# A change to a kernel

A Trainium2 kernel in Tile for eight cores. Each change is traced through the code before it is run; then its result is given, and at the end why.

## The inputs

From the reference program:

~~~python
kernel_name = 'mk_hybrid_d1_jaxref_r8_02353d'
~~~

The reference program's inputs, by name, type and shape, before any split over the cores:

~~~text
L0_attn_a_u: bfloat16 [16, 256, 128]
L0_attn_a_A_log: bfloat16 [64]
L0_attn_a_D: bfloat16 [128]
L0_attn_a_C_re: bfloat16 [128, 64]
L0_attn_a_C_im: bfloat16 [128, 64]
L0_attn_a_log_dt: bfloat16 [128]
L0_attn_b_W_attn: bfloat16 [768, 128]
L0_attn_b_W_proj: bfloat16 [128, 512]
L0_ffn_Wg: bfloat16 [128, 8]
L0_ffn_bg: bfloat16 [8]
L0_ffn_W1: bfloat16 [8, 128, 256]
L0_ffn_b1: bfloat16 [8, 256]
L0_ffn_W2: bfloat16 [8, 256, 128]
L0_ffn_b2: bfloat16 [8, 128]
~~~

## The kernel

This version passes the check below. Parts that the changes do not touch are left out, as marked.

~~~python
import math
import ml_dtypes
import numpy as np
import concourse.bass as bass
import concourse.tile as tile
from concourse import mybir
BF = mybir.dt.bfloat16
F32 = mybir.dt.float32
U32 = mybir.dt.uint32
I32 = mybir.dt.int32
DVE_MASKED = ((0, 0),)
PEAK = 38.0
ACT = mybir.ActivationFunctionType
ALU = mybir.AluOpType
AX = mybir.AxisListType
PE = mybir.EngineType.PE
ENG = mybir.EngineType
bf16 = ml_dtypes.bfloat16
def input_shard_spec():
    return {"L0_attn_a_u": (("core_a", "core_b", "hbm"), None, None)}
def _tables():
    k = np.arange(256)[:, None].astype(np.float64)
# ... lines 23 to 30 left out
    fk = np.tile(fk[None], (4, 1, 1)).reshape(128, 8 * 512)
# ... lines 32 to 45 left out
    py = (p[:, None] == p[None, :] - 16) * (1 - low)[None, :]
# ... lines 47 to 49 left out
def kernel(tc: tile.TileContext, ins: dict, outs: list) -> None:
# ... lines 51 to 58 left out
    with tc.sbuf_pool(name="const", bufs=1) as cp, tc.sbuf_pool(name="work", bufs=1) as wp:
        alog = cp.tile([128, 1], BF, name="alog")
        for h, q in enumerate((nc.scalar, nc.gpsimd)):
            q.dma_start(alog[64 * h:64 * h + 64, :], ins["L0_attn_a_A_log"][:].unsqueeze(1))
        ldt = cp.tile([128, 128], BF, name="ldt")
        nc.sync.dma_start(ldt[:], ins["L0_attn_a_log_dt"][:].partition_broadcast(128))
        nc.scalar.preload_act_table_set("natural_log_exp_and_others")
        xx = cp.tile([128, 2, 2, 128], BF, name="xx")
        nc.sync.dma_start(xx[:].rearrange("p b c m -> p b (c m)"), x_in.rearrange("b (p c) m -> p b (c m)", c=2))
        x = [xx[:, b] for b in range(2)]
        cdup = cp.tile([128, 2, 64], BF, name="cdup")
        nc.scalar.dma_start(cdup[:], ins["L0_attn_a_C_re"][:, :].unsqueeze(1).to_broadcast([128, 2, 64]))
        bfc = cp.tile([128, 704], BF, name="bfc")
# ... lines 72 to 78 left out
        cs = cp.tile([128, 2, 2, 256], BF, name="cs")
        nc.scalar.dma_start(cs[:], cs_d[:, :].rearrange("p (l c k) -> p l c k", l=2, c=2))
        fk = cp.tile([128, 4, 8, 128], BF, name="fk")
        fkv = fk_d[:, :].rearrange("p (c b k) -> p c b k", b=8, c=4)
        nc.sync.dma_start(fk[:, 2:4], fkv[:, 2:4])
        f32c = cp.tile([128, 38], F32, name="f32c")
# ... lines 85 to 90 left out
        dbc = cp.tile([128, 128], BF, name="dbc")
        nc.sync.dma_start(dbc[:], ins["L0_attn_a_D"][:].partition_broadcast(128))
        wa = cp.tile([128, 6, 128], BF, name="wa")
        nc.sync.dma_start(wa[:], ins["L0_attn_b_W_attn"].rearrange("(s o) c -> o s c", o=128))
        wpr = cp.tile([128, 4, 128], BF, name="wpr")
        nc.sync.dma_start(wpr[:], ins["L0_attn_b_W_proj"].rearrange("c (s k) -> c s k", s=4))
        wgr = cp.tile([128, 8], BF, name="wgr")
        nc.sync.dma_start(wgr[:], ins["L0_ffn_Wg"][:, :])
        wgb = cp.tile([128, 8], BF, name="wgb")
        nc.sync.dma_start(wgb[:], ins["L0_ffn_Wg"][127, :].partition_broadcast(128))
        wg = cp.tile([128, 2, 8], BF, name="wg")
        nc.gpsimd.memset(wg[:, 1, :], 0.0)
        nc.sync.dma_start(wg[127:128, 0, :], ins["L0_ffn_bg"][:].unsqueeze(0))
        w1r = cp.tile([128, 8, 256], BF, name="w1r")
        nc.sync.dma_start(w1r[0:127], ins["L0_ffn_W1"][:, 0:127, :].rearrange("e d h -> d e h"))
        w1l = cp.tile([128, 8, 256], BF, name="w1l")
        nc.sync.dma_start(w1l[:], ins["L0_ffn_W1"][:, 127, :].partition_broadcast(128))
        w1 = cp.tile([128, 8, 256], BF, name="w1")
        nc.sync.dma_start(w1[127:128], ins["L0_ffn_b1"][:, :].unsqueeze(0))
        w2 = cp.tile([128, 16, 128], BF, name="w2")
        nc.sync.dma_start(w2[:], ins["L0_ffn_W2"].rearrange("e (c p) d -> p (e c) d", p=128))
        b2 = cp.tile([8, 128], BF, name="b2")
        nc.sync.dma_start(b2[:], ins["L0_ffn_b2"][:, :])
        jv = wp.tile([128, 40], F32, name="jv")
        nc.gpsimd.iota(jv[:, 0:32], [[-8, 32]], base=0, channel_multiplier=0, allow_small_or_imprecise_dtypes=True)
        nc.gpsimd.iota(jv[:, 32:40], [[-1, 8]], base=0, channel_multiplier=0, allow_small_or_imprecise_dtypes=True)
        eps = wp.tile([128, 1], F32, name="eps")
        nc.vector.memset(eps[:], 1e-5)
        warm = wp.tile([128, 512], BF, name="warm")
        nc.vector.memset(warm[:], 0.0)
        unit = wp.tile([128, 512], BF, name="unit")
        nc.gpsimd.memset(unit[:], 1.0)
        kd = wp.tile([128, 8, 4, 32], BF, name="kd")
        nc.vector.memset(kd[:, :, :, 16:32], 0.0)
        vmt = [wp.tile([128, 2, 544], BF, name="vm%d" % b) for b in range(2)]
        vzt = [wp.tile([128, 2, 544], BF, name="vz%d" % b) for b in range(2)]
        vm = [t_[:, :, 0:512].rearrange("p t (j x) -> p t j x", j=4) for t_ in vmt]
        vz = [t_[:, :, 0:512].rearrange("p t (j x) -> p t j x", j=4) for t_ in vzt]
        xnc = {n: wp.tile([128, 2, 128], BF, name=n + "xn") for n in ("m1a", "m1b", "m2a", "m2b")}
        def ln_bn(src, pfx):
            st = wp.tile([128, 2, 6], F32, name=pfx + "st")
            for t in range(2):
                nc.vector.bn_stats(st[:, t, :], src[:, t, :])
            return st
        def ln_aggr(st, pfx):
            mv = wp.tile([128, 2, 2], F32, name=pfx + "mv")
            for t in range(2):
                nc.vector.bn_aggr(mv[:, t, :], st[:, t, :])
            return mv
        def ln_stats(src, pfx):
            return ln_aggr(ln_bn(src, pfx), pfx)
        def ln_rstd(mv, pfx):
            rs = wp.tile([128, 2], F32, name=pfx + "rs")
            nc.scalar.activation(rs[:], mv[:, :, 1], ACT.Ln, bias=eps[:])
            nc.scalar.activation(rs[:], rs[:], ACT.Exp, scale=-0.5)
            return rs
        def after(inst, prev):
            tc.add_manual_dep(inst.ins, prev.ins.name, mybir.DependencyInfo(
                mybir.DependencyClass.NoSync, mybir.DependencyReason.DATA), reason="order")
        half = wp.tile([128, 2, 2], F32, name="half")
        nc.vector.memset(half[:, 0], 0.5)
        nc.vector.memset(half[:, 1], -0.5)
        sd, ri = {}, {}
        def center(src, xn, mv):
            for t in range(2):
                r = nc.vector.tensor_scalar(xn[:, t, 0:127], src[:, t, 0:127], mv[:, t, 0:1], None, ALU.subtract)
            return r
        def spread(mv, xn, pfx, bg):
            sd[pfx] = wp.tile([128, 2], F32, name=pfx + "sd")
            ri[pfx] = wp.tile([128, 2], F32, name=pfx + "ri")
            lv = wp.tile([128, 2], F32, name=pfx + "lv")
            col = xn[:, :, 127:128].rearrange("p t o -> p (t o)")
            if bg:
                nc.vector.tensor_scalar(lv[:], mv[:, :, 1], 1e-5, None, ALU.add)
                r = nc.gpsimd.tensor_tensor(col, lv[:], half[:, 0], ALU.pow)
                after(nc.gpsimd.tensor_tensor(ri[pfx][:], lv[:], half[:, 1], ALU.pow), r)
                nc.gpsimd.tensor_tensor(sd[pfx][:], lv[:], ri[pfx][:], ALU.mult)
            else:
# ... lines 169 to 172 left out
        def pool_rstd(mv, pfx):
            rs = wp.tile([128, 2], F32, name=pfx + "rs")
            nc.vector.tensor_scalar(rs[:], mv[:, :, 1], 1e-5, None, ALU.add)
            nc.gpsimd.tensor_tensor(rs[:], rs[:], half[:, 1], ALU.pow)
            return rs
        def ln_apply(eng, src, dst, mv, rs, m=128, prev=None):
            for t in range(2):
                r = eng.tensor_scalar(dst[:, t, 0:m], src[:, t, 0:m], mv[:, t, 0:1], rs[:, t:t + 1],
                                  ALU.subtract, ALU.mult)
                if prev is not None:
                    after(r, prev)
            return r
        def layernorm(src, dst, pfx, m=128):
            mv = ln_stats(src, pfx)
            ln_apply(nc.vector, src, dst, mv, ln_rstd(mv, pfx), m)
        k1 = wp.tile([128, 4, 128], BF, name="k1")
        x1 = [wp.tile([128, 2, 128], F32, name="x1_%d" % b) for b in range(2)]
        xta1 = wp.tile([128, 256], BF, name="m1axt")
        wpz = wp.tile([128, 2, 4, 128], BF, name="wpz")
        wat = wp.tile([128, 6, 128], BF, name="wat")
        wpt = wp.tile([128, 4, 128], BF, name="wpt")
        with tc.psum_pool(name="ps_k", bufs=1) as pk, tc.manual_schedule(engines={PE, ENG.DVE, ENG.Activation, ENG.Pool}):
            kf = pk.tile([128, 4, 128], F32, name="kf")
            def heat(n):
                for i in range(4 * n):
                    nc.tensor.matmul(kf[:, i % 4], lhsT=warm[:, 0:128], rhs=warm[:, 0:128], start=True, stop=True)
            heat(8)
            nega = wp.tile([128, 1], F32, name="nega")
            dtg = wp.tile([128, 16, 4], F32, name="dtg")
# ... lines 202 to 206 left out
            ar1 = wp.tile([128, 64, 32], F32, name="ar1")
            ar2 = wp.tile([128, 64, 8], F32, name="ar2")
            dtf = dtg[:].rearrange("p g m -> p (g m)").unsqueeze(2)
            e1 = wp.tile([128, 16, 128], BF, name="e1")
            e2 = wp.tile([128, 64, 8], BF, name="e2")
            e2c = wp.tile([128, 16, 4, 8], BF, name="e2c")
            u = wp.tile([128, 2, 2, 128], BF, name="u")
            def ar1_part(eng, q):
                s = slice(16 * q, 16 * q + 16)
                eng.tensor_tensor(ar1[:, s, :], dtf[:, s].to_broadcast([128, 16, 32]),
                                  jv[:, 0:32].unsqueeze(1).to_broadcast([128, 16, 32]), ALU.mult)
            def e1_part(q):
                nc.scalar.activation(e1[:].rearrange("p g x -> p (g x)")[:, 512 * q:512 * q + 512],
                                     ar1[:, 16 * q:16 * q + 16, :].rearrange("p s a -> p (s a)"), ACT.Exp, scale=nega[:])
# ... lines 221 to 231 left out
            ct0 = pk.tile([128, 128], BF, name="tpw")
            nc.tensor.transpose(ct0[:], cdup[:].rearrange("p h n -> p (h n)"), ident)
            heat(8)
            cts = wp.tile([128, 16, 4], BF, name="cts")
# ... lines 236 to 246 left out
            ub = wp.tile([128, 2, 4, 128], BF, name="ub")
            def fwd(b):
                up = pk.tile([128, 4, 128], F32, name="up%d" % b)
                for c in range(4):
                    for lc in range(2):
                        nc.tensor.matmul(up[:, c], lhsT=cs[:, lc, c // 2, (c % 2)::2],
                                         rhs=u[:, b, lc, :], start=(lc == 0), stop=(lc == 1))
                nc.scalar.copy(ub[:, b], up[:])
            for h in range(2):
                ps = slice(64 * h, 64 * h + 64)
                kp = pk.tile([128, 16, 4, 8], F32, name="kp", bufs=2)
# ... lines 258 to 269 left out
            wgd = wp.tile([128, 8], F32, name="wgd")
            pa = [wp.tile([128, 4, 128], BF, name="pa%d" % b) for b in range(2)]
            pb = [wp.tile([128, 4, 128], BF, name="pb%d" % b) for b in range(2)]
            yy = [wp.tile([128, 4, 128], BF, name="yy%d" % b) for b in range(2)]
            dbw = wp.tile([128, 128], F32, name="dbw")
            nc.vector.tensor_scalar(dbw[:], dbc[:], 1.0 / 256, None, ALU.mult)
            kfc = [pk.tile([128, 128], F32, name="kp", bufs=2) for _ in range(2)]
# ... lines 277 to 289 left out
            wps = pk.tile([128, 4, 128], F32, name="up0")
            wpv = wps[:].rearrange("p a b -> p (a b)").bitcast(BF)
            wps2 = pk.tile([128, 4, 128], BF, name="tpw")
# ... lines 293 to 300 left out
            def conv(b, yp):
                for lc in range(2):
                    nc.tensor.matmul(yp[:, lc], lhsT=ident, rhs=x[b][:, lc, :], start=True, stop=False)
                    for c in range(4):
                        nc.tensor.matmul(yp[:, lc], lhsT=cs[:, c % 2, c // 2, lc::2], rhs=yy[b][:, c],
                                         start=False, stop=(c == 3))
                return yp
            for b in range(2):
# ... lines 309 to 318 left out
                    center(yps[0], xnc["m1a"], mva)
                    spread(mva, xnc["m1a"], "m1a", False)
                    heat(2)
                    for t in range(2):
                        nc.tensor.transpose(wps2[:, t, :], xnc["m1a"][:, t, :], ident)
                    nc.scalar.copy(xta1[:].rearrange("p (m t) -> p t m", t=2), wps2[:, 0:2])
                    nc.scalar.copy(x1[0][:], yps[0][:])
                    nc.vector.tensor_tensor(pb[b][:, 0:2], ub[:, b, 0:2], k1[:, 2:4], ALU.mult)
                    nc.vector.tensor_tensor(yy[b][:, 0:2], pa[b][:, 0:2], pa[b][:, 2:4], ALU.subtract)
                    nc.vector.tensor_tensor(yy[b][:, 2:4], pb[b][:, 0:2], pb[b][:, 2:4], ALU.add)
                if b == 0:
                    yps.append(conv(b, pk.tile([128, 2, 128], F32, name="yp0")))
            nc.gpsimd.tensor_tensor(wgd[0:127], wgr[0:127], wgb[0:127], ALU.subtract)
            nc.gpsimd.tensor_copy(wg[0:127, 0, :], wgd[0:127])
            nc.gpsimd.tensor_tensor(wg[0:127, 1, :], wgd[0:127], wg[0:127, 0, :], ALU.subtract)
            for e in range(0, 8, 2):
                nc.gpsimd.tensor_tensor(w1[0:127, e:e + 2], w1r[0:127, e:e + 2], w1l[0:127, e:e + 2], ALU.subtract)
        every = [wp.tile([128, 8, 256], BF, name="every%d" % b) for b in range(2)]
        mine = [wp.tile([128, 2, 128], BF, name="mine%d" % b) for b in range(2)]
        x2 = [wp.tile([128, 2, 128], F32, name="x2_%d" % b) for b in range(2)]
        x3 = [wp.tile([128, 2, 128], F32, name="x3_%d" % b) for b in range(2)]
        scale = 1.0 / math.sqrt(8.0)
        with tc.psum_pool(name="ps", bufs=1, reuse_waits="tile") as pp, tc.manual_schedule(engines={PE}):
            def bank(name, shape=(128, 512), dt=F32, tag="a"):
                return pp.tile(list(shape), dt, tag=tag, name=name, bufs=2 if tag == "a" else 1)
            def big(name, shape):
                return pp.tile(list(shape), F32, tag="st", name=name, bufs=2)
            def heat2(n):
                if "heat" not in res:
                    res["heat"] = big("heat", (128, 2, 512))
                hb = res["heat"]
                for i in range(n):
                    nc.tensor.matmul(hb[:, i % 2], lhsT=warm[:, 0:128], rhs=warm[:], start=True, stop=True)
            def prime(acc):
                nc.tensor.matmul(acc[:].rearrange("p t m -> p (t m)"), lhsT=warm[:, 0:128], rhs=warm[:, 0:256], start=True,
                                 stop=True, skip_group_check=True)
            applied = {}
            res = {}
            tail = []
            def ln_transpose(src, pfx, bg, xn=None, mv=None, split=False, hot=0):
                mv = mv or ln_stats(src, pfx)
                if xn is not None:
                    if bg:
                        spread(mv, xn, pfx, bg)
                    if pfx == "m1b":
                        nm = wp.tile([128, 2], F32, name="m1bnm")
                        nc.vector.tensor_scalar(nm[:], mv[:, :, 0], -1.0, None, ALU.mult)
                        for t in range(2):
                            nc.scalar.activation(xn[:, t, 0:127], src[:, t, 0:127], ACT.Identity, bias=nm[:, t:t + 1])
                        yield
                    else:
                        applied[pfx] = center(src, xn, mv)
                    if not bg:
                        spread(mv, xn, pfx, bg)
                else:
                    xn = wp.tile([128, 2, 128], BF, name=pfx + "xn")
                    rs = pool_rstd(mv, pfx) if bg else ln_rstd(mv, pfx)
                    if split:
                        yield
                    applied[pfx] = ln_apply(nc.vector, src, xn, mv, rs, prev=applied["m1bed"] if pfx == "at0" else None)
                    if pfx == "at0":
                        after(nc.vector.tensor_copy(x2[0][:], src[:]), applied[pfx])
                if hot:
                    heat2(hot)
                for i in range(3 * bg):
                    if pfx == "m2a":
                        hb = bank("hz")
                        nc.tensor.matmul(hb[:], lhsT=warm[:, 0:128], rhs=warm[:], start=True, stop=True)
                    yield
                xt = wp.tile([128, 256], BF, name=pfx + "xt")
                tp = bank(pfx + "tp", (128, 2, 128), BF)
                for t in range(2):
                    nc.tensor.transpose(tp[:, t, :], xn[:, t, :], ident)
                if pfx == "m2b":
                    heat2(2)
                dst = xt[:].rearrange("p (m t) -> p t m", t=2)
                if bg or pfx == "at0":
                    applied[pfx + "xt"] = nc.vector.tensor_copy(dst, tp[:])
                else:
                    nc.scalar.copy(dst, tp[:])
                yield
                return xt
            def moe(xs, xo, pfx, bg, alt=False):
                if pfx == "m1a":
                    xt = xta1
                    yield
                else:
                    xt = yield from ln_transpose(xs, pfx, bg, xnc[pfx], hot=4 if pfx == "m2b" else 0)
                hs, ts, ys = {}, {}, {}
                split = not bg and not alt
                accs = []
                def seed():
                    accs.append(bank(pfx + "acc", (128, 2, 128), tag="v0"))
                    prime(accs[0])
                    nc.vector.tensor_copy(accs[0][:], xs[:])
                sm = bank(pfx + "sm", (128, 2, 8), tag="a" if bg or alt else "v1")
                for t in range(2):
                    for c in range(2):
                        nc.tensor.matmul(sm[:, t, :], lhsT=xt[:, t::2], rhs=wg[:, c, :], start=(c == 0), stop=(c == 1))
                def hidden(g, half=None):
                    if half is None:
                        hp = big(pfx + "hp", (128, 2, 2, 256))
                        h = wp.tile([128, 2, 2, 256], BF, name="h", bufs=4)
                        for i in range(2):
                            for c in range(2):
                                nc.tensor.matmul(hp[:, i, c], lhsT=w1[:, 2 * g + i, c * 128:c * 128 + 128], rhs=xt[:],
                                                 start=True, stop=True)
                        if (pfx, g) == ("m1a", 0):
                            nc.scalar.activation(h[:, 0], hp[:, 0], ACT.Relu)
                            nc.vector.tensor_scalar(h[:, 1], hp[:, 1], 0.0, None, ALU.max)
                        elif alt:
                            for i in range(2):
                                r = nc.scalar.activation(h[:, i], hp[:, i], ACT.Relu)
                                if g > 0:
                                    after(r, applied[pfx + "exp"])
                        else:
                            nc.scalar.activation(h[:], hp[:], ACT.Relu)
                        hs[g] = h
                        return
                    if not half:
                        hs[g] = wp.tile([128, 2, 2, 256], BF, name="h", bufs=4)
                    hp = bank(pfx + "hp", (128, 2, 256))
                    for c in range(2):
                        nc.tensor.matmul(hp[:, c], lhsT=w1[:, 2 * g + half, c * 128:c * 128 + 128], rhs=xt[:],
                                         start=True, stop=True)
                    if (bg and not tail) or (half and not bg):
                        nc.vector.tensor_scalar(hs[g][:, half], hp[:], 0.0, None, ALU.max)
                    else:
                        nc.scalar.activation(hs[g][:, half], hp[:], ACT.Relu)
                def scale_act(g):
                    tm = wp.tile([128, 4, 128], BF, name="tm", bufs=6)
                    y = ys.pop(g)
                    for i in range(2):
                        for t in range(2):
                            nc.scalar.activation(tm[:, 2 * i + t], y[:, i, t], ACT.Copy, scale=comb[:, 2 * g + i, t:t + 1])
                    ts[g] = tm
                def outp(g):
                    tag = "v%d" % (g - 2) if alt and g > 1 else "v1" if not alt and g == 3 - bg else "a"
                    y = bank(pfx + "y", (128, 2, 2, 128), tag=tag)
                    h = hs.pop(g)
                    for i in range(2):
                        for t in range(2):
                            for c in range(2):
                                nc.tensor.matmul(y[:, i, t, :], lhsT=h[:, i, c, t::2],
                                                 rhs=w2[:, 4 * g + 2 * i + c, :], start=(c == 0), stop=(c == 1))
                    ys[g] = y
                def scale_y(g):
                    tm = wp.tile([128, 4, 128], BF, name="tm", bufs=6)
                    r = nc.vector.tensor_tensor(tm[:], ys.pop(g)[:].rearrange("p i t m -> p (i t) m"),
                                            comb[:, 2 * g:2 * g + 2, :].rearrange("p e t -> p (e t)").unsqueeze(2)
                                            .to_broadcast([128, 4, 128]), ALU.mult)
                    ts[g] = tm
                    applied[pfx + "tm"] = r
                    if bg and g > 1:
                        after(r, applied["m2b"])
                pre = split
                m8 = wp.tile([128, 2, 8], F32, name=pfx + "m8")
                ix = wp.tile([128, 2, 8], U32, name=pfx + "ix")
                for t in range(2):
                    nc.vector.max(m8[:, t, :], sm[:, t, :])
                ed = wp.tile([128, 2], F32, name=pfx + "ed")
                nc.vector.tensor_tensor(ed[:], m8[:, :, 1], m8[:, :, 0], ALU.subtract)
                applied[pfx + "ed"] = nc.vector.tensor_tensor(ed[:], ed[:], ri[pfx][:], ALU.mult)
                if not bg:
                    applied[pfx + "exp"] = nc.scalar.activation(ed[:], ed[:], ACT.Exp)
                if split:
                    hidden(0, 0)
                    hidden(0, 1)
                for t in range(2):
                    nc.vector.max_index(ix[:, t, :], m8[:, t, :], sm[:, t, :])
                ixf = wp.tile([128, 2, 2], F32, name=pfx + "ixf")
                nc.vector.tensor_copy(ixf[:], ix[:, :, 0:2])
                oh = wp.tile([128, 2, 2, 8], F32, name=pfx + "oh")
                nc.vector.tensor_tensor(oh[:].rearrange("p t i e -> p (t i) e"),
                                        io8.unsqueeze(1).to_broadcast([128, 4, 8]),
                                        ixf[:].rearrange("p t i -> p (t i)").unsqueeze(2).to_broadcast([128, 4, 8]),
                                        ALU.is_equal)
                if bg:
                    hidden(0, 0)
                    yield
                    hidden(0, 1)
                    yield
                    nc.scalar.activation(ed[:], ed[:], ACT.Exp)
                    hidden(1, 0)
                elif not split:
                    hidden(0)
                    yield
                    hidden(1)
                    yield
                else:
                    yield
                    hidden(1)
                    yield
                if alt:
                    hidden(2)
                    outp(0)
                    yield
                sp = wp.tile([128, 2], F32, name=pfx + "sp")
                nc.vector.scalar_tensor_tensor(sp[:], ed[:], 1.0, sd[pfx][:], ALU.add, ALU.mult)
                w01 = wp.tile([128, 2], F32, name=pfx + "w01")
                nc.vector.reciprocal(w01[:], sp[:])
                tw = wp.tile([128, 2, 8], F32, name=pfx + "tw")
                for t in range(2):
                    r = nc.vector.scalar_tensor_tensor(tw[:, t], oh[:, t, 1], ed[:, t:t + 1], oh[:, t, 0], ALU.mult, ALU.add)
                    if alt:
                        after(r, applied["at0xt"])
                comb = wp.tile([128, 8, 2], F32, name=pfx + "comb")
                nc.vector.tensor_tensor(comb[:].rearrange("p e t -> p t e"), tw[:],
                                        w01[:].unsqueeze(2).to_broadcast([128, 2, 8]), ALU.mult)
                cbb = wp.tile([128, 2, 8], BF, name=pfx + "cbb")
                nc.vector.tensor_tensor(cbb[:], comb[:].rearrange("p e t -> p t e"),
                                        sd[pfx][:].unsqueeze(2).to_broadcast([128, 2, 8]), ALU.mult)
                def comb_t():
                    ctp = bank(pfx + "ctp", (8, 2, 128), BF, tag="a" if bg or alt else "v1")
                    for t in range(2):
                        nc.tensor.transpose(ctp[:, t, :], cbb[:, t, :], ident)
                    cbt = wp.tile([8, 2, 128], BF, name=pfx + "cbt")
                    (nc.scalar.copy if bg else nc.vector.tensor_copy)(cbt[:], ctp[:])
                    return cbt
                def acc_b2():
                    for t in range(2):
                        nc.tensor.matmul(acc[:, t], lhsT=cbt[:, t, :], rhs=b2[:], start=(t == 0 and not split), stop=False,
                                         skip_group_check=True)
                def pair(k, a, b):
                    if (a, b) == (0, 1):
                        r = wp.tile([128, 4, 128], BF, name="tm", bufs=6)
                        nc.gpsimd.tensor_tensor(r[:], ts[a][:], ts[b][:], ALU.add)
                        ts[k] = r
                def acc_g(g):
                    for i in range(2):
                        nc.tensor.matmul(acc[:].rearrange("p t m -> p (t m)"), lhsT=ident,
                                         rhs=ts[g][:, 2 * i:2 * i + 2].rearrange("p t m -> p (t m)"),
                                         start=False, stop=(g == 3 and i == 1), skip_group_check=True)
                if bg:
                    for g in range(2):
                        yield
                        outp(g)
                        scale_y(g)
                        if g == 1:
                            pair(0, 0, 1)
                        yield
                        hidden(g + 1, 1)
                        yield
                        hidden(g + 2, 0)
                    yield
                    hidden(3, 1)
                    yield
                    outp(2)
                    yield
                    cbt = comb_t()
                    outp(3)
                    yield
                    scale_y(2)
                    scale_y(3)
                    yield
                    acc = bank(pfx + "acc", (128, 2, 128), tag="v0")
                    acc_b2()
                    acc_g(0)
                    for g in (2, 3):
                        yield
                        acc_g(g)
                    yield
                else:
                    if not alt:
                        hidden(2)
                        outp(0)
                    if pfx == "m1a":
                        seed()
                    scale_y(0)
                    if not alt:
                        yield
                    hidden(3)
                    yield
                    cbt = comb_t()
                    outp(1)
                    scale_y(1)
                    if not alt:
                        outp(2)
                    yield
                    if alt:
                        outp(2)
                        scale_y(2)
                        pair(0, 0, 1)
                        yield
                        outp(3)
                        scale_y(3)
                        yield
                    if split:
                        acc = accs[0]
                    else:
                        acc = bank(pfx + "acc", (128, 2, 128), tag="a" if alt else "v0")
                    if not alt:
                        scale_act(2)
                        outp(3)
                        scale_y(3)
                    acc_b2()
                    acc_g(0)
                    yield
                    if not alt:
                        acc_g(1)
                    acc_g(2)
                    yield
                    acc_g(3)
                if pfx == "m1a":
                    res[pfx] = acc
                    yield
                    return
                if split:
                    nc.vector.tensor_copy(xo[:, 0], acc[:, 0])
                    nc.scalar.copy(xo[:, 1], acc[:, 1])
                    yield
                    return
                r = nc.vector.tensor_tensor(xo[:], xs[:], acc[:], ALU.add)
                yield
            def last():
                pfx, xn, acc = "m2b", xnc["m2b"], res["op"]
                mv = ln_stats(acc, pfx)
                applied[pfx] = center(acc, xn, mv)
                spread(mv, xn, pfx, False)
                heat2(2)
                run(bg2, 1)
                xt = wp.tile([128, 256], BF, name="m2bxt")
                tp = bank("m2btp", (128, 2, 128), BF)
                for t in range(2):
                    nc.tensor.transpose(tp[:, t, :], xn[:, t, :], ident)
                run(bg2, 1)
                nc.scalar.copy(xt[:].rearrange("p (m t) -> p t m", t=2), tp[:])
                def mid():
                    run(bg2)
                    run(send(0))
                experts(pfx, xt, acc, dict(hy=res["heat"], y0=res["spare"], tag5="v0"), mid)
                nc.vector.tensor_copy(mine[1][:], acc)
            def experts(pfx, xt, acc, spots, mid, early_=lambda: None):
                sm = bank(pfx + "sm", (128, 2, 8), tag="v1")
                for t in range(2):
                    for c in range(2):
                        nc.tensor.matmul(sm[:, t, :], lhsT=xt[:, t::2], rhs=wg[:, c, :], start=(c == 0), stop=(c == 1))
                hy = spots["hy"]
                hs = wp.tile([128, 8, 2, 256], BF, name="hs")
                def up(e, dst):
                    for c in range(2):
                        nc.tensor.matmul(dst[:, c], lhsT=w1[:, e, c * 128:c * 128 + 128], rhs=xt[:], start=True, stop=True)
                def two(ap):
                    return ap.rearrange("p (c n) -> p c n", c=2)
# ... lines 663 to 666 left out
                m8 = wp.tile([128, 2, 8], F32, name=pfx + "m8")
                ix = wp.tile([128, 2, 8], U32, name=pfx + "ix")
                for t in range(2):
                    nc.vector.max(m8[:, t, :], sm[:, t, :])
                ed = wp.tile([128, 2], F32, name=pfx + "ed")
# ... lines 672 to 681 left out
                ixf = wp.tile([128, 2, 2], F32, name=pfx + "ixf")
                nc.vector.tensor_copy(ixf[:], ix[:, :, 0:2])
                oh = wp.tile([128, 2, 2, 8], F32, name=pfx + "oh")
# ... lines 685 to 688 left out
                sp = wp.tile([128, 2], F32, name=pfx + "sp")
                nc.vector.scalar_tensor_tensor(sp[:], ed[:], 1.0, sd[pfx][:], ALU.add, ALU.mult)
                w01 = wp.tile([128, 2], F32, name=pfx + "w01")
                nc.vector.reciprocal(w01[:], sp[:])
                tw = wp.tile([128, 2, 8], F32, name=pfx + "tw")
                for t in range(2):
                    nc.vector.scalar_tensor_tensor(tw[:, t], oh[:, t, 1], ed[:, t:t + 1], oh[:, t, 0], ALU.mult, ALU.add)
                comb = wp.tile([128, 8, 2], F32, name=pfx + "comb")
# ... lines 697 to 702 left out
                ts = [wp.tile([128, 4, 128], BF, name="tm", bufs=6) for _ in range(2)]
                def down(g, y):
                    yv = y.rearrange("p (i t m) -> p i t m", i=2, t=2)
                    for i in range(2):
                        for t in range(2):
                            for c in range(2):
                                nc.tensor.matmul(yv[:, i, t, :], lhsT=hs[:, 2 * g + i, c, t::2],
                                                 rhs=w2[:, 4 * g + 2 * i + c, :], start=(c == 0), stop=(c == 1))
                    return yv
                def scaled(g, yv, es=(0, 1)):
                    n = len(es)
                    nc.vector.tensor_tensor(ts[g][:, 2 * es[0]:2 * es[0] + 2 * n],
                                            yv[:, es[0]:es[0] + n].rearrange("p i t m -> p (i t) m"),
                                            comb[:, 2 * g + es[0]:2 * g + es[0] + n, :].rearrange("p e t -> p (e t)")
                                            .unsqueeze(2).to_broadcast([128, 2 * n, 128]), ALU.mult)
                y = down(0, spots["y0"] if "y0" in spots else bank(pfx + "y", (128, 512), tag="v1")[:])
                scaled(0, y)
                cbb = wp.tile([128, 2, 8], BF, name=pfx + "cbb")
# ... lines 721 to 731 left out
                rs = [wp.tile([128, 2, 128], BF, name=pfx + "rs%d" % g) for g in range(2)]
# ... lines 733 to 737 left out
                cbt = wp.tile([8, 2, 128], BF, name=pfx + "cbt")
# ... lines 739 to 741 left out
                for e in (5, 6, 4, 7):
                    if e == 4 or (xb and e == 6):
                        yb = two((hy if e == 4 else xb)[:, 1])[:, :, 0:128]
                    else:
# ... lines 746 to 750 left out
                    tl[e] = wp.tile([128, 2, 128], BF, name="tl", bufs=4)
# ... lines 752 to 767 left out
            qmm = {}
            def late_q():
                nc.vector.tensor_copy(qt[0][:, 2:4], qmm[0](1)[:])
                yield
            def diag(ap):
                return ap.rearrange("p (j y) -> p j y", j=4)[:, :, 0:128].rearrange(
                    "p j (c e) -> p j c e", c=4)[:, :, :, 0:8]
            def prep(b, bg):
                pfx = "at%d" % b
                xt = yield from ln_transpose(x2[b] if bg else res["m1a"], pfx, bg, split=not bg)
                xta[b] = xt
                xz = wp.tile([128, 2, 64], BF, name="xz%d" % b)
                nc.gpsimd.tensor_copy(xz[:], xt[:].rearrange("p (c h m) -> p c h m", c=2, h=2)[:, :, 0, :])
                qt[b] = wp.tile([128, 4, 256], BF, name="qt%d" % b)
                kt[b] = wp.tile([128, 8, 256], BF, name="kt%d" % b)
                kb = kbs[b] = wp.tile([128, 256], BF, name="kb%d" % b)
                kp = bank("kps", (128, 256), tag="a" if bg else "v1")
                nc.tensor.matmul(kp[:], lhsT=wat[:, 4, :], rhs=xt[:], start=True, stop=True)
                def q_mm(sp, b=b, xt=xt):
                    qp = bank("qps", (128, 2, 256))
                    for s in range(2):
                        nc.tensor.matmul(qp[:, s], lhsT=wat[:, 2 * sp + s, :], rhs=xt[:], start=True, stop=True)
                    return qp
                qmm[b] = q_mm
                if bg:
                    nc.vector.tensor_copy(kb[:], kp[:])
                    nc.vector.tensor_copy(qt[b][:, 0:2], q_mm(0)[:])
                    for i in (0, 4):
                        nc.vector.tensor_scalar(kt[b][:, i, :], kb[:], hm[:, i:i + 1], None, ALU.mult)
                    yield
                    nc.vector.tensor_copy(qt[b][:, 2:4], q_mm(1)[:])
                    yield
                else:
                    nc.scalar.copy(qt[b][:, 0:2], q_mm(0)[:])
                    for i in (0, 4):
                        nc.vector.tensor_scalar(kt[b][:, i, :], kp[:], hm[:, i:i + 1], None, ALU.mult)
                    nc.vector.tensor_copy(kb[:], kp[:])
                    yield
                    hb = bank("hz", tag="v0")
                    for _ in range(2):
                        nc.tensor.matmul(hb[:], lhsT=warm[:, 0:128], rhs=warm[:], start=True, stop=True)
                for i in (1, 5):
                    nc.vector.tensor_scalar(kt[b][:, i, :], kb[:], hm[:, i:i + 1], None, ALU.mult)
                yield
                vp = bank("vps", (128, 3, 128), tag="a" if bg else "v1")
                for t in range(2):
                    nc.tensor.matmul(vp[:, t, :], lhsT=xt[:, 128 * t:128 * t + 128], rhs=wat[:, 5, :], start=True, stop=True)
                nc.tensor.matmul(vp[:, 2, :], lhsT=xz[:].rearrange("p c m -> p (c m)"), rhs=wat[:, 5, :], start=True, stop=True)
                def heads(ap):
                    return ap.rearrange("p (c j d) -> p j c d", c=4, j=4)
                for t in range(2):
                    nc.vector.tensor_copy(diag(vmt[b][:, t]), heads(vp[:, t]))
                for z in range(2):
                    ps = slice(64 * z, 64 * z + 64)
                    prepped[b] = nc.vector.tensor_copy(diag(vzt[b][ps, z]), heads(vp[ps, 2]))
                for i in (2, 6, 3, 7):
                    nc.gpsimd.tensor_tensor(kt[b][:, i, :], kb[:], hm[:, i:i + 1].to_broadcast([128, 256]), ALU.mult)
                ctm[b] = wp.tile([128, 2, 4, 256], BF, name="ctm%d" % b)
                yield
            mx = wp.tile([128, 2, 2], F32, name="mx")
            def guard(b):
                with tc.high_priority(offset=-300):
                    r = nc.vector.tensor_reduce(mx[:, b, 0:1], qt[b][:], AX.XY, ALU.max, apply_absolute_value=True)
                after(r, prepped[1] if b else applied["m1btm"])
                with tc.high_priority(offset=-300):
                    r = nc.vector.tensor_reduce(mx[:, b, 1:2], kbs[b][:], AX.X, ALU.max, apply_absolute_value=True)
                after(r, prepped[1] if b else applied["m1btm"])
                yield
            flag = wp.tile([1, 1], I32, name="flag")
            def verdict():
                bd = wp.tile([128, 2], BF, name="bd")
                nc.vector.tensor_tensor(bd[:], mx[:, :, 0], mx[:, :, 1], ALU.mult)
                yield
                yield
                bt = bank("bt", (1, 2, 128))
                for b in range(2):
                    nc.tensor.matmul(bt[:, b], lhsT=bd[:, b:b + 1], rhs=blk, start=True, stop=True)
                pk_ = wp.tile([1, 1], F32, name="pk_")
                nc.vector.tensor_reduce(pk_[:], bt[:].rearrange("p b n -> p (b n)"), AX.X, ALU.max)
                nc.vector.tensor_scalar(pk_[:], pk_[:], PEAK / scale, None, ALU.is_le)
                nc.vector.tensor_copy(flag[:], pk_[:])
                yield
            def exact_attention(pending):
                nc.vector.tensor_copy(x3[0][:], x2[0][:])
                vt = [wp.tile([128, 2, 128], BF, name="vt%d" % b) for b in range(2)]
                ob = [wp.tile([128, 2, 512], BF, name="ob%d" % b) for b in range(2)]
# ... lines 854 to 859 left out
                with tc.For_i(0, 16, 1) as h:
                    for b in range(2):
                        km = wp.tile([128, 256], BF, name="km", bufs=2)
                        nc.vector.tensor_scalar(km[:], kbs[b][:], h16[:, bass.ds(h, 1)], None, ALU.mult)
                        with tc.For_i(0, 4, 1) as g:
                            for t in range(2):
# ... lines 866 to 868 left out
                                sm = wp.tile([128, 256], F32, name="ssm", bufs=2)
# ... lines 870 to 872 left out
                                nm = wp.tile([128, 4], F32, name="snm", bufs=2)
                                nc.vector.tensor_reduce(nm[:, 0:1], sm[:], AX.X, ALU.max)
                                nc.vector.tensor_scalar(nm[:, 1:2], nm[:, 0:1], -scale, None, ALU.mult)
                                pe_ = wp.tile([128, 256], BF, name="spe", bufs=2)
# ... lines 877 to 882 left out
                                ptt = wp.tile([128, 2, 128], BF, name="sptt", bufs=2)
# ... lines 884 to 890 left out
                with tc.For_i(0, 4, 1) as g:
                    for b in range(2):
                        for t in range(2):
                            tp = bank("sot", (128, 128), BF)
                            nc.tensor.transpose(tp[:], ob[b][:, t, bass.ds(g * 128, 128)], ident)
                            ot = wp.tile([128, 128], BF, name="sot_", bufs=2)
# ... lines 897 to 915 left out
            def scores(b, sp, j, pi):
                q2 = qt[b][:, 2 * sp:2 * sp + 2, :]
                if True:
                    cr = [(ci, slice(64 * ci, 64 * ci + 64), dict(skip_group_check=True, tile_position=(64 * ci, 0)))
                          for ci in range(2)]
                    if j < 4:
# ... lines 922 to 933 left out
                        pt = wp.tile([128, 2, 2, 256], BF, name="pt", bufs=10)
                    else:
                        st = big("stz", (128, 2, 4, 2, 64))
                        pre = (b, sp) not in DVE_MASKED
                        if pre:
                            for z in range(2):
# ... lines 940 to 943 left out
                        for jj in range(4):
                            for z in range(2):
                                for ci, r, kw in cr:
                                    nc.tensor.matmul(st[64 * z:64 * z + 64, ci, jj],
                                                     lhsT=kt[b][r, 4 * pi + jj, 128 * z:128 * z + 64],
                                                     rhs=q2[r, :, 128 * z:128 * z + 64], start=not pre, stop=not pre or jj == 3,
                                                     skip_group_check=True, tile_position=(64 * ci, 64 * z))
                        pt = wp.tile([128, 2, 4, 2, 64], BF, name="pt", bufs=10)
                    sl = "p a b c -> p (a b c)" if j < 4 else "p a b c d -> p (a b c d)"
                    nc.scalar.activation(pt[:].rearrange(sl), st[:].rearrange(sl), ACT.Exp, scale=scale)
                    if j == 4 and pre:
                        pass
                    elif j == 4:
# ... lines 957 to 964 left out
            def pvs(b, sp, j, pts):
                zf = (b, sp) == (1, 1)
                if j == (4 if zf else 0):
                    oacc[b, sp] = [pp.tile([128, 2, 256], F32, name="v%d" % t) for t in range(2)]
                bk = oacc[b, sp]
                def mm(i, kk, c, q, rhs, start, stop):
                    o = slice(32 * c, 32 * c + 32)
                    nc.tensor.matmul(bk[i][o, :, q], lhsT=kk[:, o], rhs=rhs, start=start, stop=stop,
                                     skip_group_check=True, tile_position=(0, 32 * c))
                if j < 4:
                    for c in range(4):
                        mm(j // 2, vm[b][:, 0, j], c, slice(64, 256), pts[c % 2][:, c // 2, :, 64:256], j == 0 and not zf, False)
                    for c in range(4):
                        mm(j // 2, vm[b][:, 1, j], c, slice(192, 256), pts[c % 2][:, c // 2, :, 0:64], False, j == 3)
                else:
                    for jj in range(4):
                        for z in range(2):
                            for c in range(4):
                                mm(jj // 2, vz[b][:, z, jj], c, slice(128 * z, 128 * z + 64), pts[c % 2][:, c // 2, jj],
                                   jj in (0, 2) and z == 0 and (zf or jj == 2), jj == 1 and z == 1)
                if j in (1 if zf else 4, 3):
                    i = int(j == 3)
                    if i == 0:
                        late[:] = [wp.tile([128, 2, 256], BF, name="ob", bufs=4) for _ in range(2)]
# ... lines 989 to 995 left out
            def closing(pz, p2, p3):
                tail.append(1)
                opx = big("op", (128, 2, 512))
                res["op"] = opx[:, 0, 0:256].rearrange("p (t m) -> p t m", t=2)
# ... lines 1000 to 1006 left out
                def add(lhs, c, q, rhs, stop=False):
                    nc.tensor.matmul(sums[32 * c:32 * c + 32, :, q], lhsT=lhs, rhs=rhs, start=False, stop=stop,
                                     skip_group_check=True, tile_position=(0, 32 * c))
# ... lines 1010 to 1013 left out
                for j, pts in ((2, p2[3]), (3, p3[3])):
                    if j == 2:
                        pvs(*p2)
                    for t, q, k in ((0, slice(64, 256), slice(64, 256)), (1, slice(192, 256), slice(0, 64))):
                        for c in range(4):
                            add(onej[:, 32 * j:32 * j + 32], c, q, pts[c % 2][:, c // 2, :, k], j == 3 and t == 1)
                pvs(*p3)
                finish(sums)
                run(bg2, 1)
            fin = []
            def finish(sums=None):
                while fin:
                    b, sp, ob, parts = fin.pop()
                    if True:
                        early = sums is not None
                        if not early:
                            sums = bank("sums", (128, 2, 256))
                        rc = wp.tile([128, 2, 256], F32, name="rc", bufs=2)
                        rb = wp.tile([128, 2, 256], BF, name="rb", bufs=2)
# ... lines 1033 to 1044 left out
            onej = wp.tile([128, 160], BF, name="onej")
            onez = wp.tile([128, 2, 160], BF, name="onez")
# ... lines 1047 to 1051 left out
            def attention(bs, lag):
                pend = []
                for b in bs:
                    for sp in range(2):
                        for j in (4, 0, 1, 2, 3) if (b, sp) == (1, 1) else (0, 1, 4, 2, 3):
                            p0 = scores(b, sp, j, 0)
                            if not fin or fin[0][:2] != (0, 1):
                                finish()
                            while len(pend) >= lag + ((b, sp) == (0, 0)):
# ... lines 1061 to 1065 left out
                            if (b, sp, j) == (1, 0, 0):
                                pvs(*pend.pop(0))
                            elif fin and fin[0][:2] == (0, 1):
                                finish()
                            flight[:] = [pt for e in pend for pt in e[3]]
                            yield b, sp, j
                closing(zs[0], *pend)
            def proj(b, sps):
                op = bank("op", (128, 2, 128)) if b == 0 else res["op"]
                n = 0
                for sp in sps:
                    for s in (2 * sp, 2 * sp + 1):
                        for t in range(2):
                            for k in range(2):
                                nc.tensor.matmul(op[:, t, :], lhsT=ctm[b][:, k, s, t::2], rhs=wpz[:, k, s, :],
                                                 start=n == 0 and b == 0, stop=n > 8 * len(sps) - 5 and k == 1, skip_group_check=True)
                                n += 1
                        if n < 8 * len(sps) and (sps == (0,) or s == 1):
                            yield
                if b:
                    return
                nc.vector.tensor_tensor(x3[b][:], (x3 if sps == (1,) else x2)[b][:], op[:], ALU.add)
                if sps != (1,):
                    yield
            def send(b):
                o = out.rearrange("(r b) (p c) m -> b p r (c m)", b=2, c=2)[b]
                cuts = (0, 128) if b == 0 else (0, 32, 64, 96, 128)
                parts = [slice(lo, up) for lo, up in zip(cuts, cuts[1:])]
                with tc.collective(replica_groups=[list(range(8))], shared_outs=[every[b][:]], sems=len(parts)) as cc:
                    for ps, sem in zip(parts, cc.sems):
                        cc.remote_dma_broadcast_einops(every[b][ps], mine[b][ps].rearrange("p t m -> p (t m)"),
                                                       remote_sem=sem, repeat="R p f -> S p R f")
                    for i, (ps, sem) in enumerate(zip(parts, cc.sems)):
                        cc.wait_inc(sem, 16, acquire=[every[b][ps]])
                        (nc.sync, nc.scalar)[i % 2].dma_start(o[ps], every[b][ps])
                yield
            def chain(*gs):
                for g in gs:
                    yield from g
            def run(g, n=10 ** 9):
                for _ in range(n):
                    try:
                        next(g)
                    except StopIteration:
                        return False
                return True
            def pause(n):
                for _ in range(n):
                    yield
            mB = moe(x1[1], x2[1], "m1b", False, True)
            pA = prep(0, False)
            acc0 = bank("m1aacc", (128, 2, 128), tag="v0")
            prime(acc0)
            nc.scalar.copy(acc0[:], x1[0][:])
            res["m1a"] = acc0[:]
            def mid0():
                yp = big("yp1", (128, 2, 2, 128))
                nc.vector.tensor_copy(x1[1][:], conv(1, yp[:, 0])[:])
            hy0 = big("m1ahp", (128, 2, 512))
            experts("m1a", xta1, res["m1a"], dict(hy=hy0, tag5="v1"), mid0, lambda: run(mB, 1))
            for b in range(2):
                for tl in (vmt[b][:, 0], vmt[b][:, 1]):
                    for lo in (16, 256):
                        nc.gpsimd.memset(tl[:, lo:lo + 272].rearrange("p (j y) -> p j y", j=2)[:, :, 0:128].rearrange(
                            "p j (c e) -> p j c e", c=4)[:, :, :, 0:8], 1.0)
                for z in range(2):
                    for lo in (16, 256):
                        nc.gpsimd.memset(vzt[b][64 * z:64 * z + 64, z, lo:lo + 272].rearrange("p (j y) -> p j y", j=2)
                                         [:, :, 0:128].rearrange("p j (c e) -> p j c e", c=4)[:, :, :, 0:8], 1.0)
            for i in range(2):
                for k in range(4):
                    after(nc.gpsimd.tensor_scalar(wpz[:, i, k], wpt[:, k], f32c[:, 36 + i:37 + i], None, ALU.mult),
                          applied["m1ars"])
            for g, n in ((pA, 1), (mB, 3), (pA, 1), (mB, 1), (pA, 1), (mB, 1)):
                with tc.high_priority(offset=400 if g is pA else 0):
                    run(g, n)
            done = []
            def mark(g):
                yield from g
                done.append(1)
            bg1 = chain(pA, mB, late_q(), mark(prep(1, True)), guard(1), pause(1), verdict())
            bg2 = chain(pause(1), proj(0, (1,)), moe(x3[0], mine[0], "m2a", True))
            bg = bg1
            pp0 = proj(0, (0,))
            for n, at in enumerate(attention((0, 1), 2)):
                with tc.high_priority(offset=200):
                    run(bg, 1 if n == 0 else at[:3] != (1, 1, 3))
                    while at == (0, 1, 3) and not done:
                        run(bg1, 1)
                if at == (0, 0, 3, 0):
                    run(guard(0))
                if at in ((0, 1, 2), (0, 1, 3)):
                    run(pp0, 1)
                if at == (1, 0, 1):
                    run(bg1)
                    ok = nc.values_load(flag[0:1, 0:1], min_val=0, max_val=1)
                    with tc.If(ok == 0, preferred_fallthrough_block=False):
                        exact_attention(list(flight))
                    bg = bg2
            pB = proj(1, (0, 1))
            run(pB, 1)
            run(bg2, 1)
            run(pB)
            run(bg2, 1)
            last()
            run(send(1))
~~~

## The check

Each version is built for the chip and then run in the instruction-level simulator with its race detector on. The run must end, and the outputs must be finite and agree with the reference within bounds. A version can fail by a data race, a semaphore race, a deadlock, NaN or inf, wrong values, a read of memory that it has not written, or a refusal by the build. The simulator fills memory that was never written with NaN and refuses most reads of bytes that still belong to an earlier tile. Tile gives a tile its slot at its first write; tiles of one tag take their slots in the order in which the code first writes them, while other ready work may be reordered; a deadlock over slots is found when the kernel is built.

## Change 1, to the kernel above

~~~diff
--- before.py
+++ after.py
@@ -380,7 +380,7 @@
                         after(nc.vector.tensor_copy(x2[0][:], src[:]), applied[pfx])
                 if hot:
                     heat2(hot)
-                for i in range(3 * bg):
+                for i in range((3 if pfx == "m2a" else 1) * bg):
                     if pfx == "m2a":
                         hb = bank("hz")
                         nc.tensor.matmul(hb[:], lhsT=warm[:, 0:128], rhs=warm[:], start=True, stop=True)
@@ -441,7 +441,7 @@
                     for c in range(2):
                         nc.tensor.matmul(hp[:, c], lhsT=w1[:, 2 * g + half, c * 128:c * 128 + 128], rhs=xt[:],
                                          start=True, stop=True)
-                    if (bg and not tail) or (half and not bg):
+                    if alt or (bg and not tail) or (half and not bg):
                         nc.vector.tensor_scalar(hs[g][:, half], hp[:], 0.0, None, ALU.max)
                     else:
                         nc.scalar.activation(hs[g][:, half], hp[:], ACT.Relu)
@@ -587,11 +587,14 @@
                     scale_y(0)
                     if not alt:
                         yield
-                    hidden(3)
+                        hidden(3)
                     yield
                     cbt = comb_t()
                     outp(1)
                     scale_y(1)
+                    for i in range(2 * alt):
+                        yield
+                        hidden(3, i)
                     if not alt:
                         outp(2)
                     yield
@@ -1143,7 +1146,7 @@
             def mark(g):
                 yield from g
                 done.append(1)
-            bg1 = chain(pA, mB, late_q(), mark(prep(1, True)), guard(1), pause(1), verdict())
+            bg1 = chain(pA, mB, mark(prep(1, True)), guard(1), pause(1), verdict())
             bg2 = chain(pause(1), proj(0, (1,)), moe(x3[0], mine[0], "m2a", True))
             bg = bg1
             pp0 = proj(0, (0,))
@@ -1152,6 +1155,8 @@
                     run(bg, 1 if n == 0 else at[:3] != (1, 1, 3))
                     while at == (0, 1, 3) and not done:
                         run(bg1, 1)
+                if at == (0, 0, 2):
+                    run(late_q())
                 if at == (0, 0, 3, 0):
                     run(guard(0))
                 if at in ((0, 1, 2), (0, 1, 3)):
~~~

### Trace

1. The diff by hunk.
- Hunk 1: in `ln_transpose` the wait loop has 3 trips for "m2a" and 1 for any other `bg` caller, which is only "at1".
- Hunk 2: a half-sized `hidden` with `alt` puts its relu on `nc.vector`, reading a tag "a" bank and writing `h`.
- Hunk 3: for m1b, `hidden(3)` leaves the "st" tag and becomes two halves in "a" after `scale_y(1)`, with two more yields.
- Hunk 4: `late_q()` leaves the `bg1` chain.
- Hunk 5: `late_q()` runs at `(0, 0, 2)`, taking one "a" bank and writing `qt[0][:, 2:4]`.

2. Generator arithmetic for mB. Segments 1 and 2 are in `ln_transpose`. Segment 3 holds `hidden(0)`, 4 `hidden(1)`, 5 `hidden(2)` and `outp(0)`, 6 the combine weights and `scale_y(0)`. Before the change, 7 held `outp(1)`, 8 `outp(2)`, 9 `outp(3)`, 10 to 12 the accumulation. Afterwards 7 holds `comb_t`, `outp(1)` and `scale_y(1)`, 8 `hidden(3, 0)`, 9 `hidden(3, 1)`, 10 `outp(2)`, 11 `outp(3)`, 12 to 14 the accumulation.

3. Where do these fall in the attention loop? The lambda gives mB one segment if `experts` calls it (that line is left out), and the list gives 3+1+1, so six are used. pA has five yields with three used. Thus `bg1` steps 1 and 2 are pA, step 3 is segment 7, step 6 is segment 10, step 7 is segment 11, step 10 is segment 14. Part of `attention` is left out, yet `at == (0, 0, 3, 0)` shows an extra yield per item with a 4-tuple. With two yields per item, `(0, 0, 3, 0)` is step 9. The old chain reached `late_q` at exactly step 9, just before `guard(0)` reads all of `qt[0]`, so the count agrees with the passing code.

4. Can m1b's `outp(2)` and `outp(3)` meet the attention accumulators? Their tags are "v0" and "v1", one buffer each, and `oacc` uses the names v0 and v1. If `oacc` took a slot first, y would wait for later PE work on a manually ordered PE queue: a deadlock. In `(0, 0)` the pop needs `len(pend) >= 3`. Items are 0, 1, 4, 2, 3, so the first pop comes in item j=2, after step 6 at `(0, 0, 4)`. Segment 10, `outp(2)` into v0, is step 6. It is issued before `pvs(0,0,0)` writes v0, with nothing to spare, and its reader `scale_y(2)` waits on nothing from that pvs.

5. `outp(3)` is step 7, at `(0, 0, 2, 0)`, issued after that pvs. Does it come too late? `pvs` calls tile() for both v0 and v1 at j=0, but the slot goes by first write. At j=0 the calls are `mm(j // 2, ...)`, so index 0: only v0 is written. At j=1 it is again index 0. v1 is first written at j=4 through `jj // 2` with jj=2. The pops are j=0 in item j=2, j=1 in item j=3, and j=4 in `(0, 1, 0)`. So y(3) owns v1 from step 7, its DVE read is in the same segment, and `oacc` v1 follows it. This closes by first-write order. The earlier v1 use `vps` is in step 2.

6. Halves of `hidden(3)`. `range(2 * alt)` is 0, 1. `half` 0 is not None, so `hs[3]` is made there in tag h, with four buffers for g = 0..3 and the same first-write order as before. hp is 128×2×256 fp32, which is 2 KiB, one bank. The VectorE reads one PSUM input and writes bf16 into SBUF, which is legal; the Trainium skill restricts narrow dtypes only for writes into PSUM. Both halves are written before `outp(3)` pops `hs[3]`. The dropped `after(r, applied[pfx + "exp"])` was a NoSync ordering hint on ScalarE and carries no data.

7. Tag "a", two buffers. Segment 7 takes ctp and y(1), segments 8 and 9 one hp each; every one has a reader in its own segment. acc is first written in segment 12, step 8 at `(0, 0, 2)`, and is held until step 10. `late_q` follows step 8 in that same trip and takes the other buffer, with its DVE copy right there. Could a third tile be wanted while acc is open? A `sums` bank needs `fin`, filled after pvs j=3 of (0,0), popped only in `(0, 1)`; `op` starts at `(0, 1, 2)`. Neither overlaps, and even then qps frees itself through its copy. The `start=True` of the q matmuls clears bits in its own bank only, so acc keeps its partial sum.

8. Is `qt[0][:, 2:4]` written before its reads? The tuple `(0, 0, 2)` is yielded at the end of the item. `qmm[0]` was set in pA's third segment, before the loop. Both are traced after the copy, so the dependencies are RAW. `applied["m1btm"]` exists since segment 6.

9. prep(1). It starts at step 11, after segment 14 has traced the write of `x2[1]`. With one trip in the wait loop it has six yields, steps 11 to 16, against 10 to 17 before. `done` and `guard(1)` come at step 17, while scores of b=1 start after step 20. The pause is 18, bd is 19, and bt is step 21. `op` of `pp0` occupies an "a" bank from step 18 to 20, where bg1 takes none. `run(bg1)` at `(1, 0, 1)` finishes the rest before `values_load`. The shorter loop only drops filler yields: the at1 transposes still depend on `xn` by tracked access.

10. DVE ordering between `scale_y(3)`, the halved relus and the q copy: each depends on PE work placed before it, and that PE work depends on earlier DVE results. pvs(0,0,0) needs v0 free through `scale_y(2)`, whose inputs are the y(2) matmuls and comb, both earlier. No cycle is formed.

11. Weighing. No fault was found. The tag "st" loses one user and needs no further slot. The riskiest access is m1b's last two y tiles in v0 and v1: y(2) precedes the first pop by one step, and y(3) is safe because `mm(j // 2, ...)` leaves v1 unwritten until j=4. The remaining doubt is the unseen lines of `attention`, whose yield count agrees with the old placement of `late_q`. The forecast is a pass.

Verdict before the run: it passes the check (chance of passing: 85 in 100).

### Result

The version passed the check.

## Why change 1 passed

A near version read memory that it had not written, or went out of bounds:

~~~text
concourse.bass_interp.WorkerFailure: Worker process crashed during simulation: 1 (exit code 1), 2 (exit code 1), 3 (exit code 1), 4 (exit code 1), 5 (exit code 1), 6 (exit code 1), 7 (exit code 1), 8 (exit code 1)
Worker 1 raised RuntimeError: Attempt to read data for sbuf tensor qt0_774 (id: 127) accessed memory that's partially uninitialized
(The other workers' errors are in this exception's `raised`, and on stderr.)
~~~

From that version to this one:

~~~diff
--- before.py
+++ after.py
@@ -1147,5 +1147,5 @@
                 yield from g
                 done.append(1)
-            bg1 = chain(pA, mB, late_q(), mark(prep(1, True)), guard(1), pause(1), verdict())
+            bg1 = chain(pA, mB, mark(prep(1, True)), guard(1), pause(1), verdict())
             bg2 = chain(pause(1), proj(0, (1,)), moe(x3[0], mine[0], "m2a", True))
             bg = bg1
@@ -1156,4 +1156,6 @@
                     while at == (0, 1, 3) and not done:
                         run(bg1, 1)
+                if at == (0, 0, 2):
+                    run(late_q())
                 if at == (0, 0, 3, 0):
                     run(guard(0))
~~~

The riskiest point is the second half of `qt[0]`. `late_q()` alone writes `qt[0][:, 2:4]`. `guard(0)` reduces all of `qt[0]`, and `scores(0, 1, ...)` takes `2 * sp:2 * sp + 2`, which is 2:4.

The change gives the `alt` expert generator 14 yields instead of 12. With six used before the loop, eight remain, on trips 3 to 10. Left in the chain, `late_q()` would slip from trip 9 to trip 11, while `guard(0)` runs on trip 9, `(0, 0, 3, 0)`. `if at == (0, 0, 2): run(late_q())` fixes the write at trip 8. These trip numbers assume that the part left out calls the `early_` lambda once and that `attention` yields twice per item.

The near version still had `late_q()` in the chain, and its message says `qt0_774` was "partially uninitialized". That fits 0:2 written and 2:4 not. The message names no instruction; the reader is likely the `guard(0)` reduction, because it reads both halves of `qt[0]`, while `scores(0, 1, ...)` reads only 2:4.

The rule comes from the code and from how Tile tracks access. A read traced before its write is ordered before it, so no semaphore makes it wait for the later value. The checker then refuses the unwritten bytes.

On a chip. No chip run of this version is shown, and a pass in the simulator leaves that open.

The trace in hindsight. The forecast was right. Steps 3 and 8 decide it: step 3 finds the old `late_q` at step 9, just before `guard(0)`, and step 8 shows the new place one trip ahead of that reader. The trace never moved the old call forward by the two added yields, to 11, which is the near version's fault. Steps 3, 4, 5, 7, 8 and 9 rest on left-out lines of `attention`; the lambda call in step 3 rests on left-out lines of `experts`. Step 5's placing of the pop before `outp(3)` is a guess about where the first yield stands. The pass shows that no deadlock over v0 or v1 arises, which was the riskiest access named in step 11.

To carry over. When a change adds yields to a generator in a chain that also holds a tile's only write, recount the trip of that write against each reader driven by a fixed loop index.
